# A change to a kernel

A Trainium2 kernel in raw Bass. Each change is traced through the code before it is run; then its result is given, and at the end why.

## The inputs

From the reference program:

~~~python
kernel_name = 'mk_prb_d2_jaxref_r8_8bfe52'
~~~

The reference program's inputs, by name, type and shape:

~~~text
L0_attn_x: float32 [4, 512, 128]
L0_attn_ln_g: float32 [128]
L0_attn_ln_b: float32 [128]
L0_attn_w_qkv: float32 [128, 384]
L0_attn_b_qkv: float32 [384]
L0_attn_w_gate: float32 [128, 128]
L0_attn_b_gate: float32 [128]
L0_attn_w_proj: float32 [128, 128]
L0_attn_b_proj: float32 [128]
L0_ffn_router_W: float32 [128, 8]
L0_ffn_router_b: float32 [8]
L0_ffn_ln_g: float32 [8, 128]
L0_ffn_ln_b: float32 [8, 128]
L0_ffn_W1: float32 [8, 128, 512]
L0_ffn_b1: float32 [8, 512]
L0_ffn_W2: float32 [8, 512, 128]
L0_ffn_b2: float32 [8, 128]
L1_attn_Wq: float32 [128, 128]
L1_attn_bq: float32 [128]
L1_attn_Wk: float32 [128, 128]
L1_attn_bk: float32 [128]
L1_attn_Wv: float32 [128, 128]
L1_attn_bv: float32 [128]
L1_attn_Wo: float32 [128, 128]
L1_attn_bo: float32 [128]
L1_attn_R: float32 [8, 8]
L1_ffn_wqkv: float32 [2, 128, 1536]
L1_ffn_q_scale: float32 [2, 64]
L1_ffn_k_scale: float32 [2, 64]
L1_ffn_wo: float32 [2, 512, 128]
L1_ffn_ln_g: float32 [2, 128]
L1_ffn_ln_b: float32 [2, 128]
L1_ffn_w1: float32 [2, 128, 682]
L1_ffn_b1: float32 [2, 682]
L1_ffn_w2: float32 [2, 341, 128]
L1_ffn_b2: float32 [2, 128]
~~~

## The kernel

This version passes the check below. Parts that the changes do not touch are left out, as marked.

~~~python
from contextlib import ExitStack
import concourse.bass as bass
from concourse import mybir
F32 = mybir.dt.float32
U32 = mybir.dt.uint32
ALU = mybir.AluOpType
ACT = mybir.ActivationFunctionType
AX_X = mybir.AxisListType.X
P = 128
B, N = 4, 512
T = N // P
U = 2
H0, D0 = 16, 8
HV = H0 * (D0 + 1)
E, FF = 8, 512
FC = FF // P
L, H1, D1, W = 2, 8, 64, 64
HP = H1 // 2
HID = 341
HC = [(0, 128), (128, 128), (256, 85)]
KEYS = P + W
EPS = 1e-5
QK_SCALE = 8.0
NEG = -1.0e30
C_ID, C_CAUSAL, C_HM, C_BAND, C_IOTA, C_MHALF, C_NHB = 0, 128, 256, 272, 464, 472, 488
NC = 616
NR, NCV = 1032, 68
# ... lines 28 to 52 left out
def build(nc, A, out):
    with ExitStack() as ctx:
        def sb(name, shape, dt=F32):
            return ctx.enter_context(nc.sbuf_tensor(name, shape, dt))
        def sem(name):
            return ctx.enter_context(nc.semaphore(name))
        def bc(ap, axis, n):
            v = ap.unsqueeze(axis)
            return v.broadcast_to(v.shape[:axis] + (n,) + v.shape[axis + 1:])
# ... lines 62 to 67 left out
        mhalf = cst[:, C_MHALF:C_MHALF + 16]
# ... lines 69 to 96 left out
        ring = sb("ring", [P, 2, FC * N])
# ... lines 98 to 109 left out
        gs = sb("gs", [P, U, T])
        den0 = sb("den0", [P, U, T, H0])
        ssq = sb("ssq", [P, U, 16])
        rn = sb("rn", [P, U, 16])
        mx = sb("mx", [P, U, 2, 2])
        nmx = sb("nmx", [P, U, 2, 2])
        rs = sb("rs", [P, U, 2, H1])
        rsi = sb("rsi", [P, U, H1])
        NA = 13056
        arena = sb("arena", [P, U, NA])
        def carve(sizes, at=0):
            got = {}
            for name, size in sizes:
                got[name] = arena[:, :, at:at + size]
                at += size
            assert at <= NA, at
            return got
        a0 = carve([("xhat", 512), ("xnT", 512), ("xnormT", 512), ("xhatT", 512), ("qkvg", 2048),
                    ("gn", 512), ("me", 1024), ("qk", 1024), ("vext", T * HV), ("qT", 512), ("kT", 512),
                    ("sT", 1024), ("att", 512), ("attT", 512), ("gT", 512), ("S", 3 * HV), ("xe", 1024)])
        a1 = carve([("kT", 2048), ("qT", 1024), ("v", 1536), ("qn", 1024), ("t1", 1024), ("t2", 1024),
                    ("sm", 768), ("P", 1024), ("PT", 1024), ("on", 512), ("oT", 512), ("hT", 512)])
        a2 = carve([("x1T", 512), ("qs", 512), ("ks", 512), ("sqq", 512), ("sqk", 512), ("qp", 512),
                    ("kp", 512), ("vt", 512), ("kve", HV), ("o1", 512), ("o1T", 512)])
        hid = a1["kT"][:, :, 0:1536]
        gg = a1["qn"]
        hn, hnT = a1["on"], a1["oT"]
        def tiles(ap, u, t):
            return ap[:, u, t * P:(t + 1) * P]
        ps = ctx.enter_context(nc.psum_tensor("ps", [P, 8, 512], F32))
        def bank(u, i):
            return ps[:, 4 * u + i, :]
        def cols(ap, t, w=P):
            return ap[:, t * w:(t + 1) * w]
# ... lines 144 to 150 left out
        def lsem(name):
            s = sem(name)
            loop_sems.append(s)
            return s
# ... lines 155 to 175 left out
        l1_num = lsem("l1_num"); l1_o = lsem("l1_o"); l1_oT_done = lsem("l1_oT_done")
        l1_oT = lsem("l1_oT"); l1_out = lsem("l1_out"); l1_bo = lsem("l1_bo"); x_l1 = lsem("x_l1")
        qk1_done = lsem("qk1_done"); sq_ready = lsem("sq_ready"); ss_ready = lsem("ss_ready")
        rn_ready = lsem("rn_ready"); normed = lsem("normed"); rot2_ready = lsem("rot2_ready")
        rotated = lsem("rotated"); v1_done = lsem("v1_done"); v1_ready = lsem("v1_ready")
        qkT1_done = lsem("qkT1_done"); qkT1_ready = lsem("qkT1_ready")
        scores1_done = lsem("scores1_done"); masked = lsem("masked"); exp_done = lsem("exp_done")
# ... lines 183 to 194 left out
        HD = D1 // 2
# ... lines 196 to 213 left out
            def _(pool):
                for i, name in enumerate(("WqT", "WkT", "WvT", "WoT")):
                    pool.dma_start(wl1[:, i, :], A[name]).then_inc(l1_loaded, 16)
                pool.dma_start(wqkv[:], A["L1_ffn_wqkv"].rearrange("l h n -> h l n")).then_inc(layers_loaded, 16)
                pool.dma_start(w1[:], A["L1_ffn_w1"].rearrange("l h n -> h l n")).then_inc(layers_loaded, 16)
                for l in range(L):
                    pool.dma_start(wo[:, l], A["L1_ffn_wo"][l].rearrange("(c p) h -> p c h", p=P)).then_inc(layers_loaded, 16)
                    for j, (c0, n) in enumerate(HC):
                        pool.dma_start(w2[0:n, l, j], A["L1_ffn_w2"][l][c0:c0 + n]).then_inc(layers_loaded, 16)
            @block.vector
            def _(dve):
                dve.wait_ge(small_loaded, 16 * 6)
                for l in range(L):
                    for c in range(2):
                        for q in range(2):
                            nc.vector.tensor_tensor(tabs[:, l, c, :, q, :], rot_raw[:, c, :, q, :],
                                                    bc(qksc[:, c, l, q, :], 1, T), ALU.mult)
                nc.vector.tensor_scalar(bl1[:], bl1_raw, D0 ** -0.5, None, ALU.mult)
                nc.vector.tensor_tensor(Rblk[:].rearrange("p (h d) -> p h d", h=H0), bc(R8, 1, H0),
                                        bc(headmask, 2, D0), ALU.mult).then_inc(tabs_made, 1)
                dve.wait_ge(tabs_made, 1)
# ... lines 235 to 238 left out
        SCORE, PTB, OB, PREP = (0, 1), (2, 3), (4, 5), (6, 7)
        SLOTS = HP * T
        def prep_index(l, t, u):
            return (l * T + t) * U + u
        def unit_index(l, s, u):
            return (l * SLOTS + s) * U + u
        def keys_of(t):
            return (t * P - W, (t + 1) * P, 0) if t else (0, P, W)
        with nc.Fori(0, B // U) as it:
            with nc.Block() as block:
                @block.sync
                def _(sp):
                    for u in range(U):
                        sp.dma_start(x[:, u], xv[:, bass.ds(it * U + u, 1)].rearrange("p b t d -> p (b t) d")).then_inc(x_loaded[u], 16)
                    for u in range(U):
                        sp.wait_ge(out_ready, u + 1)
                        sp.dma_start(ov[:, bass.ds(it * U + u, 1)].rearrange("p b t d -> p (b t) d"), x[:, u]).then_inc(out_stored, 16)
                    sp.wait_ge(out_stored, 16 * U)
                @block.gpsimd
                def _(pool):
                    g = nc.gpsimd
                    def rsqrt_var(n):
                        u = n % U
                        pool.wait_ge(var_ready, n + 1)
                        g.tensor_tensor(rstd[:, u], ve[:, u], mhalf[:, 0:T], ALU.pow).then_inc(rstd_ready, 1)
# ... lines 264 to 280 left out
                                            bc(tiles(a0["qT"], u, t), 1, H0), bc(headmask, 2, P),
# ... lines 282 to 296 left out
                    for u in range(U):
# ... lines 298 to 300 left out
                        g.tensor_copy(a2["kve"][:, u, P:HV], headmask).then_inc(zeros_ready, 1)
                        g.tensor_tensor(x[:, u], x[:, u], bc(bvo[:, 1, :], 1, T), ALU.add).then_inc(l1_bo, 1)
                    for u in range(U):
                        for i, (s, d) in enumerate((("qs", "sqq"), ("ks", "sqk"))):
                            pool.wait_ge(l1_qs, 2 * u + i + 1)
                            g.tensor_tensor(a2[d][:, u], a2[s][:, u], a2[s][:, u], ALU.mult).then_inc(l1_sq, 1)
                    def rsqrt_ss(pi):
                        pool.wait_ge(ss_ready, pi + 1)
                        g.tensor_tensor(rn[:, pi % U], ssq[:, pi % U], mhalf, ALU.pow).then_inc(rn_ready, 1)
                    def rotate2(l, t, u):
                        pi = prep_index(l, t, u)
                        pool.wait_ge(normed, pi + 1)
                        q = a1["qn"][:, u].rearrange("p (q h d) -> p q h d", q=2, h=H1)
                        o = a1["t2"][:, u].rearrange("p (q h d) -> p q h d", q=2, h=H1)
                        for a, b in ((0, HD), (HD, 0)):
                            last = g.tensor_tensor(o[:, :, :, a:a + HD], q[:, :, :, b:b + HD],
                                                   bc(tabs[:, l, 1, t, :, a:a + HD], 2, H1), ALU.mult)
                        last.then_inc(rot2_ready, 1)
                    pool.wait_ge(layers_loaded, N_LAYERS)
                    for l in range(L):
                        for t in range(T):
                            for u in range(U):
                                rsqrt_ss(prep_index(l, t, u))
                                rotate2(l, t, u)
                        for u in range(U):
                            pool.wait_ge(y_transposed, 2 + 4 * l + u + 1)
                            g.tensor_tensor(xn[:, u], xn[:, u], bc(b2l[:, l], 1, T), ALU.add).then_inc(y_b2, 1)
                        for u in range(U):
                            rsqrt_var(6 + 2 * l + u)
                @block.scalar
                def _(act):
# ... lines 332 to 369 left out
                    def shifted(inst, u):
                        act.wait_ge(y_transposed, inst + 1)
                        if inst < U:
                            a.activation(a2["x1T"][:, u], bank(u, 0), ACT.Copy)
                            act.wait_ge(zeros_ready, u + 1)
                        a.activation(a1["hT"][0:64, u], bank(u, 0)[0:64], ACT.Copy)
                        a.activation(a1["hT"][64:128, u, 1:N], bank(u, 0)[64:128, 0:N - 1], ACT.Copy).then_inc(hT_ready, 1)
# ... lines 377 to 383 left out
                    for u in range(U):
                        for i, name in enumerate(("qp", "kp")):
                            act.wait_ge(l1_feat, 2 * u + i + 1)
                            a.activation(a2[name][:, u], bank(u, i), ACT.Exp).then_inc(l1_exp, 1)
                    for u in range(U):
                        act.wait_ge(l1_oT_done, u + 1)
                        a.activation(a2["o1T"][:, u], bank(u, 1), ACT.Copy).then_inc(l1_oT, 1)
                    act.wait_ge(layers_loaded, N_LAYERS)
                    for l in range(L):
                        def squares(t, u):
                            pi = prep_index(l, t, u)
                            act.wait_ge(qk1_done, pi + 1)
                            a.activation(a1["t1"][:, u].rearrange("p (q c) -> p q c", q=2), ps[:, 6:8, :], ACT.Square).then_inc(sq_ready, 1)
                        def values(t, u):
                            pi = prep_index(l, t, u)
                            act.wait_ge(v1_done, pi + 1)
                            a.activation(a1["v"][:, u, (t % 3) * 512:(t % 3 + 1) * 512], ps[:, 6, :], ACT.Copy).then_inc(v1_ready, 1)
                        def qk_transposed(t, u):
                            pi = prep_index(l, t, u)
                            act.wait_ge(qkT1_done, 2 * pi + 1)
                            a.activation(a1["qT"][:, u, (t % 2) * 512:(t % 2 + 1) * 512], ps[:, 7, :], ACT.Copy).then_inc(qkT1_ready, 1)
                            act.wait_ge(qkT1_done, 2 * pi + 2)
                            kv = a1["kT"][:, u].rearrange("p (c k) -> p c k", c=HP)[:, :, t * P:(t + 1) * P]
                            a.activation(kv, ps[:, 6, :].rearrange("p (c k) -> p c k", c=HP), ACT.Copy).then_inc(qkT1_ready, 1)
                        def exps(s, u):
                            t, hp = s // HP, s % HP
                            ui = unit_index(l, s, u)
                            k0, k1, _ = keys_of(t)
                            n = k1 - k0
                            act.wait_ge(masked, ui + 1)
                            if s >= 2:
                                act.wait_ge(PT_done, ui - 3)
                            for i in range(2):
                                smv = a1["sm"][:, u].rearrange("p (r i k) -> p r i k", r=2, i=2)[:, s % 2, i, 0:n]
                                pv = a1["P"][:, u].rearrange("p (r i k) -> p r i k", r=2, i=2)[:, s % 2, i, 2 * P - n:2 * P]
                                last = a.activation(pv, smv, ACT.Exp, scale=QK_SCALE, bias=nmx[:, u, s % 2, i:i + 1],
                                                    accum_out=rs[:, u, t % 2, 2 * hp + i:2 * hp + i + 1])
                            last.then_inc(exp_done, 1)
                        def probs_moved(s):
                            u, t = 0, s // HP
                            ui = unit_index(l, s, u)
                            act.wait_ge(PT_done, ui + 1)
                            if s >= 2:
                                act.wait_ge(av_done, ui - 3)
                            b0 = 0 if t else 1
                            dst = a1["PT"][:, u, (s % 2) * 512:(s % 2 + 1) * 512].rearrange("p (i b k) -> p i b k", i=2, b=2)[:, :, b0:2]
                            a.activation(dst, ps[:, PTB[u], :].rearrange("p (i b k) -> p i b k", i=2, b=2)[:, :, b0:2], ACT.Copy).then_inc(PT_ready[0], 1)
                        squares(0, 0)
                        values(0, 0)
                        squares(0, 1)
                        values(0, 1)
                        qk_transposed(0, 0)
                        qk_transposed(0, 1)
                        for s in range(SLOTS + HP):
                            t1, ph = s // HP + 1, s % HP
                            if s < SLOTS:
                                exps(s, 0)
                            if 1 <= s <= SLOTS:
                                probs_moved(s - 1)
                            if s < SLOTS:
                                exps(s, 1)
                            if t1 < T:
                                if ph == 0:
                                    squares(t1, 0)
                                if ph == 1:
                                    values(t1, 0)
                                    squares(t1, 1)
                                if ph == 2:
                                    values(t1, 1)
                                    qk_transposed(t1, 0)
                                if ph == 3:
                                    qk_transposed(t1, 1)
                            if s >= 6 and ph == 2:
                                for u in range(U):
                                    pi = prep_index(l, (s - 6) // HP, u)
                                    act.wait_ge(oT_done, pi + 1)
                                    a.activation(a1["oT"][:, u], ps[:, PTB[u], :], ACT.Copy).then_inc(oT_ready, 1)
                        for u in range(U):
                            shifted(2 + 4 * l + u, u)
# ... lines 463 to 477 left out
                def _(dve):
                    v = nc.vector
                    steps = [0]
                    def step(ins):
                        steps[0] += 1
                        return ins.then_inc(dve_step, 1)
                    def settle():
                        dve.wait_ge(dve_step, steps[0])
                    def norm_stats(u, src):
                        for t in range(T):
                            last = v.bn_stats(stats[:, u, t], src(t))
                        step(last)
                        settle()
                        for t in range(T):
                            last = v.bn_aggr(mv[:, u, t], stats[:, u, t])
                        step(last)
                        settle()
                        v.tensor_scalar(ve[:, u], mv[:, u, :, 1], EPS, None, ALU.add).then_inc(var_ready, 1)
                    def norm_apply(n, u, dst, src, ready):
                        dve.wait_ge(rstd_ready, n + 1)
                        for t in range(T):
                            last = v.tensor_scalar(dst(t), src(t), mv[:, u, t, 0:1], rstd[:, u, t:t + 1], ALU.subtract, ALU.mult)
                        last.then_inc(ready, 1)
# ... lines 501 to 580 left out
                        v.tensor_tensor(a0["S"][:, u].rearrange("p (c h d) -> p c h d", c=3, h=H0),
                                        bank(u, 2)[:, 0:3 * HV].rearrange("p (c h d) -> p c h d", c=3, h=H0),
                                        bc(bc(headmask, 2, D0 + 1), 1, 3), ALU.mult).then_inc(state_ready, 1)
                    def attended(n):
                        t, u = n // U, n % U
                        dve.wait_ge(out0_done, 4 * n + 4)
                        o = bank(u, 2 + t // 2)[:, (t % 2) * HV:(t % 2 + 1) * HV].rearrange("p (h d) -> p h d", h=H0)
                        step(v.tensor_scalar(den0[:, u, t], o[:, :, D0], EPS, None, ALU.add))
                        settle()
                        step(v.reciprocal(den0[:, u, t], den0[:, u, t]))
                        settle()
                        v.tensor_tensor(tiles(a0["att"], u, t).rearrange("p (h d) -> p h d", h=H0), o[:, :, 0:D0],
                                        bc(den0[:, u, t], 2, D0), ALU.mult).then_inc(att_ready, 1)
# ... lines 594 to 659 left out
                    for l in range(L):
                        def sums(t, u):
                            pi = prep_index(l, t, u)
                            dve.wait_ge(sq_ready, pi + 1)
                            step(v.reduce_sum(ssq[:, u], a1["t1"][:, u].rearrange("p (g d) -> p g d", d=D1), AX_X))
                            settle()
                            v.tensor_scalar(ssq[:, u], ssq[:, u], 1e-24, None, ALU.max).then_inc(ss_ready, 1)
                        def normalise(t, u):
                            pi = prep_index(l, t, u)
                            dve.wait_ge(rn_ready, pi + 1)
                            v.tensor_tensor(a1["qn"][:, u].rearrange("p (g d) -> p g d", d=D1),
                                            ps[:, 6:8, :].rearrange("p q (h d) -> p (q h) d", d=D1),
                                            bc(rn[:, u], 2, D1), ALU.mult).then_inc(normed, 1)
                            dve.wait_ge(normed, pi + 1)
                            step(v.tensor_tensor(a1["t1"][:, u].rearrange("p (q h d) -> p q h d", q=2, h=H1),
                                                 a1["qn"][:, u].rearrange("p (q h d) -> p q h d", q=2, h=H1),
                                                 bc(tabs[:, l, 0, t], 2, H1), ALU.mult))
                        def rotate(t, u):
                            pi = prep_index(l, t, u)
                            settle()
                            dve.wait_ge(rot2_ready, pi + 1)
                            v.tensor_tensor(a1["t1"][:, u], a1["t1"][:, u], a1["t2"][:, u], ALU.add).then_inc(rotated, 1)
                        def mask_max(s, u):
                            t = s // HP
                            ui = unit_index(l, s, u)
                            k0, k1, b0 = keys_of(t)
                            n = k1 - k0
                            dve.wait_ge(scores1_done, ui + 1)
                            if s >= 2:
                                dve.wait_ge(exp_done, ui - 3)
                            for i in range(2):
                                smv = a1["sm"][:, u].rearrange("p (r i k) -> p r i k", r=2, i=2)[:, s % 2, i, 0:n]
                                last = v.tensor_tensor_reduce(out=smv, in0=ps[:, SCORE[i], 0:n],
                                                              in1=band[:, b0:b0 + n], scale=1.0, scalar=3 * NEG,
                                                              op0=ALU.add, op1=ALU.max, accum_out=mx[:, u, s % 2, i:i + 1])
                            step(last)
                            settle()
                            v.tensor_scalar(nmx[:, u, s % 2], mx[:, u, s % 2], -QK_SCALE, None, ALU.mult).then_inc(masked, 1)
                        def probs_moved(s):
                            u, t = 1, s // HP
                            ui = unit_index(l, s, u)
                            dve.wait_ge(PT_done, ui + 1)
                            if s >= 2:
                                dve.wait_ge(av_done, ui - 3)
                            b0 = 0 if t else 1
                            dst = a1["PT"][:, u, (s % 2) * 512:(s % 2 + 1) * 512].rearrange("p (i b k) -> p i b k", i=2, b=2)[:, :, b0:2]
                            v.tensor_copy(dst, ps[:, PTB[u], :].rearrange("p (i b k) -> p i b k", i=2, b=2)[:, :, b0:2]).then_inc(PT_ready[1], 1)
                        for u in range(U):
                            sums(0, u)
                            normalise(0, u)
                        for u in range(U):
                            rotate(0, u)
                        for s in range(SLOTS + HP):
                            t1, ph = s // HP + 1, s % HP
                            if s < SLOTS:
                                for u in range(U):
                                    mask_max(s, u)
                            if t1 < T and 1 <= ph < 3:
                                rotate(t1, ph - 1)
                            if t1 < T and ph < 2:
                                sums(t1, ph)
                            if 1 <= s <= SLOTS:
                                probs_moved(s - 1)
                            if t1 < T and ph < 2:
                                normalise(t1, ph)
                            if s >= 5 and ph == 1:
                                t = (s - 5) // HP
                                for u in range(U):
# ... lines 728 to 762 left out
                def _(pe):
                    mm = nc.tensor.matmul
                    def transpose(dst, src):
                        return nc.tensor.transpose(dst, src, ident)
# ... lines 767 to 801 left out
                    def scores0(i):
                        n, hg = i // 4, i % 4
                        t, u = n // U, n % U
                        if hg == 0:
                            pe.wait_ge(qexp_ready, n + 1)
                            pe.wait_ge(qkT_ready, 2 * u + 2)
                        before = i - 2 if hg >= 2 else i - 6
                        if before >= 0:
                            pe.wait_ge(sT_masked, before + 1)
                        mm(bank(u, hg % 2), tiles(a0["kT"], u, t), ring[:, n % 2, hg * 512:(hg + 1) * 512],
                           start=True, stop=True).then_inc(scores0_done, 1)
# ... lines 813 to 820 left out
                                mm(o, tiles(a0["qT"], u, t), a0["S"][:, u, (t - 1) * HV:t * HV], start=True, stop=False)
# ... lines 822 to 846 left out
                    def hidden(n):
                        u, e = n // E, n % E
                        pe.wait_ge(xe_ready, n + 1)
                        for f in range(FC):
                            hc = n * FC + f
                            if e or f >= 2:
                                pe.wait_ge(gelu_done, hc - 1)
                            mm(bank(u, hc % 2), W1[:, e, f * P:(f + 1) * P], a0["xe"][:, u, (e % 2) * N:(e % 2 + 1) * N],
                               start=True, stop=True).then_inc(h0_done, 1)
                    def expert_out(n):
                        u, e = n // E, n % E
                        pe.wait_ge(gelu_done, n * FC + FC)
                        if e >= 2:
                            pe.wait_ge(y_added, n - 1)
                        elif e == 1:
                            pe.wait_ge(x_base, u + 1)
                        for t in range(T):
                            for f in range(FC):
                                last = mm(cols(bank(u, 2 + (e + 1) % 2), t), ring[:, n % 2, f * N + t * P:f * N + (t + 1) * P],
                                          W2[:, e, f, :], start=(f == 0), stop=(f == FC - 1))
                        last.then_inc(y0_done, 1)
# ... lines 868 to 873 left out
                    def transpose_state(u):
                        for t in range(T):
                            last = transpose(cols(bank(u, 0), t), xn[:, u, t])
                        last.then_inc(y_transposed, 1)
# ... lines 878 to 920 left out
                    for l in range(L):
# ... lines 922 to 924 left out
                        def project_qk(t, u):
                            pi = prep_index(l, t, u)
                            if u:
                                pe.wait_ge(v1_ready, pi)
                                pe.wait_ge(normed, pi)
                            elif t:
                                pe.wait_ge(qkT1_ready, 2 * pi)
                            for i in range(2):
                                last = mm(ps[:, PREP[i], :], tiles(a1["hT"], u, t), wqkv[:, l, i * 512:(i + 1) * 512], start=True, stop=True)
                            last.then_inc(qk1_done, 1)
                        def project_v(t, u):
                            pi = prep_index(l, t, u)
                            pe.wait_ge(normed, pi + 1)
                            mm(ps[:, 6, :], tiles(a1["hT"], u, t), wqkv[:, l, 1024:1536], start=True, stop=True).then_inc(v1_done, 1)
                        def transpose_qk(t, u):
                            pi = prep_index(l, t, u)
                            pe.wait_ge(rotated, pi + 1)
                            for i, bk in enumerate((7, 6)):
                                if u:
                                    pe.wait_ge(qkT1_ready, 2 * pi - 1 + i)
                                elif i == 0:
                                    pe.wait_ge(normed, pi + 2)
                                else:
                                    pe.wait_ge(v1_ready, pi + 2)
                                for c in range(HP):
                                    last = transpose(cols(ps[:, bk, :], c), a1["t1"][:, u, i * 512 + c * P:i * 512 + (c + 1) * P])
                                last.then_inc(qkT1_done, 1)
                        def scores(s, u):
                            t, hp = s // HP, s % HP
                            ui = unit_index(l, s, u)
                            k0, k1, _ = keys_of(t)
                            pe.wait_ge(qkT1_ready, 2 * prep_index(l, t, u) + 2)
                            if s or u:
                                pe.wait_ge(masked, ui)
                            for i in range(2):
                                r = slice(64 * i, 64 * i + 64)
                                last = mm(ps[:, SCORE[i], 0:k1 - k0],
                                          a1["qT"][r, u, (t % 2) * 512 + hp * P:(t % 2) * 512 + (hp + 1) * P],
                                          a1["kT"][r, u, hp * N + k0:hp * N + k1], start=True, stop=True)
                            last.then_inc(scores1_done, 1)
                        def transpose_probs(s, u):
                            t = s // HP
                            ui = unit_index(l, s, u)
                            if s:
                                pe.wait_ge(PT_ready[u], l * SLOTS + s)
                            if s >= 7 and s % HP == 3:
                                pe.wait_ge(y_updated, prep_index(l, (s - 7) // HP, u) + 1)
                            if s >= 6 and s % HP == 2:
                                pe.wait_ge(oT_ready, prep_index(l, (s - 6) // HP, u) + 1)
                            pe.wait_ge(exp_done, ui + 1)
                            for i in range(2):
                                for b in range(0 if t else 1, 2):
                                    src = a1["P"][:, u, ((s % 2) * 2 + i) * 256 + b * P:((s % 2) * 2 + i) * 256 + (b + 1) * P]
                                    last = transpose(cols(ps[:, PTB[u], :], 2 * i + b), src)
                            last.then_inc(PT_done, 1)
                        def weigh_values(s, u):
                            t, hp = s // HP, s % HP
                            ui = unit_index(l, s, u)
                            pe.wait_ge(PT_ready[u], l * SLOTS + s + 1)
                            if hp == 0 and t:
                                pe.wait_ge(o_normed, prep_index(l, t - 1, u) + 1)
                            for i in range(2):
                                h = 2 * hp + i
                                for b in range(0 if t else 1, 2):
                                    vs = (t - 1 + b) % 3
                                    last = mm(ps[:, OB[u], h * D1:(h + 1) * D1],
                                              a1["PT"][:, u, (s % 2) * 512 + (2 * i + b) * P:(s % 2) * 512 + (2 * i + b + 1) * P],
                                              a1["v"][:, u, vs * 512 + h * D1:vs * 512 + (h + 1) * D1],
                                              start=(b == 0 or t == 0), stop=(b == 1))
                            last.then_inc(av_done, 1)
# ... lines 995 to 1000 left out
                        for s in range(SLOTS + HP):
                            t1, ph = s // HP + 1, s % HP
                            for u in range(U):
                                if s < SLOTS:
                                    scores(s, u)
                                if 1 <= s <= SLOTS:
                                    transpose_probs(s - 1, u)
                                if t1 < T:
                                    if (ph, u) == (0, 1):
                                        project_qk(t1, 0)
                                    if (ph, u) == (1, 0):
                                        project_v(t1, 0)
                                    if (ph, u) == (1, 1):
                                        project_qk(t1, 1)
                                    if (ph, u) == (2, 0):
                                        project_v(t1, 1)
                                    if (ph, u) == (2, 1):
                                        transpose_qk(t1, 0)
                                    if (ph, u) == (3, 0):
                                        transpose_qk(t1, 1)
                                if 2 <= s <= SLOTS + 1:
                                    weigh_values(s - 2, u)
                            if s >= 6 and ph == 2:
                                for u in range(U):
                                    pi = prep_index(l, (s - 6) // HP, u)
                                    pe.wait_ge(o_normed, pi + 1)
                                    pe.wait_ge(PT_ready[u], l * SLOTS + min(s, SLOTS))
                                    for c in range(HP):
                                        last = transpose(cols(ps[:, PTB[u], :], c), a1["on"][:, u, c * P:(c + 1) * P])
# ... lines 1030 to 1076 left out
_INS = ["L0_attn_w_qkv", "L0_attn_w_gate", "L0_attn_w_proj", "L0_attn_b_proj", "L0_ffn_router_W", "L0_ffn_W1",
        "L0_ffn_W2", "L0_ffn_b2", "L1_attn_R", "L1_ffn_wqkv", "L1_ffn_wo", "L1_ffn_w1", "L1_ffn_w2"]
def kernel(**inputs):
# ... lines 1080 to 1103 left out
    for name, a in arrays.items():
        A[name] = nc.dram_tensor(f"in_{name}", a.shape, mybir.dt.from_np(a.dtype), kind="ExternalInput").ap()
        feed[f"in_{name}"] = a
    out = nc.dram_tensor("out", (B, N, P), F32, kind="ExternalOutput").ap()
# ... lines 1108 to 1111 left out
~~~

## The check

Each version is built for the chip and then run in the instruction-level simulator with its race detector on. The run must end, and the outputs must be finite and agree with the reference within bounds. A version can fail by a data race, a semaphore race, a deadlock, NaN or inf, wrong values, a read of memory that it has not written, or a refusal by the build. The simulator fills memory that was never written with NaN and refuses most reads of bytes that still belong to an earlier tile.

## Change 1, to the kernel above

~~~diff
--- before.py
+++ after.py
@@ -110,7 +110,7 @@
         gs = sb("gs", [P, U, T])
         den0 = sb("den0", [P, U, T, H0])
         ssq = sb("ssq", [P, U, 16])
-        rn = sb("rn", [P, U, 16])
+        rn = sb("rn", [P, U, 2, 16])
         mx = sb("mx", [P, U, 2, 2])
         nmx = sb("nmx", [P, U, 2, 2])
         rs = sb("rs", [P, U, 2, H1])
@@ -176,7 +176,7 @@
         l1_num = lsem("l1_num"); l1_o = lsem("l1_o"); l1_oT_done = lsem("l1_oT_done")
         l1_oT = lsem("l1_oT"); l1_out = lsem("l1_out"); l1_bo = lsem("l1_bo"); x_l1 = lsem("x_l1")
         qk1_done = lsem("qk1_done"); sq_ready = lsem("sq_ready"); ss_ready = lsem("ss_ready")
-        rn_ready = lsem("rn_ready"); normed = lsem("normed"); rot2_ready = lsem("rot2_ready")
+        rn_ready = lsem("rn_ready"); raw_ready = lsem("raw_ready"); rot_sum = lsem("rot_sum"); rot2_ready = lsem("rot2_ready")
         rotated = lsem("rotated"); v1_done = lsem("v1_done"); v1_ready = lsem("v1_ready")
         qkT1_done = lsem("qkT1_done"); qkT1_ready = lsem("qkT1_ready")
         scores1_done = lsem("scores1_done"); masked = lsem("masked"); exp_done = lsem("exp_done")
@@ -304,24 +304,32 @@
                         for i, (s, d) in enumerate((("qs", "sqq"), ("ks", "sqk"))):
                             pool.wait_ge(l1_qs, 2 * u + i + 1)
                             g.tensor_tensor(a2[d][:, u], a2[s][:, u], a2[s][:, u], ALU.mult).then_inc(l1_sq, 1)
-                    def rsqrt_ss(pi):
-                        pool.wait_ge(ss_ready, pi + 1)
-                        g.tensor_tensor(rn[:, pi % U], ssq[:, pi % U], mhalf, ALU.pow).then_inc(rn_ready, 1)
                     def rotate2(l, t, u):
-                        pi = prep_index(l, t, u)
-                        pool.wait_ge(normed, pi + 1)
+                        pool.wait_ge(raw_ready, prep_index(l, t, u) + 1)
                         q = a1["qn"][:, u].rearrange("p (q h d) -> p q h d", q=2, h=H1)
                         o = a1["t2"][:, u].rearrange("p (q h d) -> p q h d", q=2, h=H1)
                         for a, b in ((0, HD), (HD, 0)):
                             last = g.tensor_tensor(o[:, :, :, a:a + HD], q[:, :, :, b:b + HD],
                                                    bc(tabs[:, l, 1, t, :, a:a + HD], 2, H1), ALU.mult)
                         last.then_inc(rot2_ready, 1)
+                    def inverse_norms(l, t, u):
+                        pool.wait_ge(ss_ready, prep_index(l, t, u) + 1)
+                        g.tensor_tensor(rn[:, u, t % 2], ssq[:, u], mhalf, ALU.pow).then_inc(rn_ready, 1)
+                    def scale_k(l, t, u):
+                        pi = prep_index(l, t, u)
+                        pool.wait_ge(rot_sum, pi + 1)
+                        pool.wait_ge(rn_ready, pi + 1)
+                        k = a1["t1"][:, u, 512:1024].rearrange("p (h d) -> p h d", h=H1)
+                        g.tensor_tensor(k, k, bc(rn[:, u, t % 2, H1:16], 2, D1), ALU.mult).then_inc(rotated, 1)
                     pool.wait_ge(layers_loaded, N_LAYERS)
                     for l in range(L):
                         for t in range(T):
-                            for u in range(U):
-                                rsqrt_ss(prep_index(l, t, u))
-                                rotate2(l, t, u)
+                            rotate2(l, t, 0)
+                            inverse_norms(l, t, 0)
+                            rotate2(l, t, 1)
+                            scale_k(l, t, 0)
+                            inverse_norms(l, t, 1)
+                            scale_k(l, t, 1)
                         for u in range(U):
                             pool.wait_ge(y_transposed, 2 + 4 * l + u + 1)
                             g.tensor_tensor(xn[:, u], xn[:, u], bc(b2l[:, l], 1, T), ALU.add).then_inc(y_b2, 1)
@@ -390,10 +398,19 @@
                         a.activation(a2["o1T"][:, u], bank(u, 1), ACT.Copy).then_inc(l1_oT, 1)
                     act.wait_ge(layers_loaded, N_LAYERS)
                     for l in range(L):
+                        def raw(t, u):
+                            pi = prep_index(l, t, u)
+                            act.wait_ge(qk1_done, pi + 1)
+                            if t:
+                                act.wait_ge(rot2_ready, pi - 1)
+                                act.wait_ge(rot_sum, pi - 1)
+                            a.activation(a1["qn"][:, u].rearrange("p (q c) -> p q c", q=2), ps[:, 6:8, :], ACT.Copy).then_inc(raw_ready, 1)
                         def squares(t, u):
                             pi = prep_index(l, t, u)
-                            act.wait_ge(qk1_done, pi + 1)
-                            a.activation(a1["t1"][:, u].rearrange("p (q c) -> p q c", q=2), ps[:, 6:8, :], ACT.Square).then_inc(sq_ready, 1)
+                            act.wait_ge(raw_ready, pi + 1)
+                            if t:
+                                act.wait_ge(qkT1_done, 2 * pi - 2)
+                            a.activation(a1["t1"][:, u], a1["qn"][:, u], ACT.Square).then_inc(sq_ready, 1)
                         def values(t, u):
                             pi = prep_index(l, t, u)
                             act.wait_ge(v1_done, pi + 1)
@@ -416,7 +433,8 @@
                             for i in range(2):
                                 smv = a1["sm"][:, u].rearrange("p (r i k) -> p r i k", r=2, i=2)[:, s % 2, i, 0:n]
                                 pv = a1["P"][:, u].rearrange("p (r i k) -> p r i k", r=2, i=2)[:, s % 2, i, 2 * P - n:2 * P]
-                                last = a.activation(pv, smv, ACT.Exp, scale=QK_SCALE, bias=nmx[:, u, s % 2, i:i + 1],
+                                last = a.activation(pv, smv, ACT.Exp, scale=rn[:, u, t % 2, 2 * hp + i:2 * hp + i + 1],
+                                                    bias=nmx[:, u, s % 2, i:i + 1],
                                                     accum_out=rs[:, u, t % 2, 2 * hp + i:2 * hp + i + 1])
                             last.then_inc(exp_done, 1)
                         def probs_moved(s):
@@ -428,10 +446,10 @@
                             b0 = 0 if t else 1
                             dst = a1["PT"][:, u, (s % 2) * 512:(s % 2 + 1) * 512].rearrange("p (i b k) -> p i b k", i=2, b=2)[:, :, b0:2]
                             a.activation(dst, ps[:, PTB[u], :].rearrange("p (i b k) -> p i b k", i=2, b=2)[:, :, b0:2], ACT.Copy).then_inc(PT_ready[0], 1)
-                        squares(0, 0)
-                        values(0, 0)
-                        squares(0, 1)
-                        values(0, 1)
+                        for u in range(U):
+                            raw(0, u)
+                            squares(0, u)
+                            values(0, u)
                         qk_transposed(0, 0)
                         qk_transposed(0, 1)
                         for s in range(SLOTS + HP):
@@ -440,17 +458,17 @@
                                 exps(s, 0)
                             if 1 <= s <= SLOTS:
                                 probs_moved(s - 1)
+                            if t1 < T:
+                                if ph < 2:
+                                    raw(t1, ph)
+                                if ph == 3:
+                                    qk_transposed(t1, 0)
                             if s < SLOTS:
                                 exps(s, 1)
                             if t1 < T:
-                                if ph == 0:
-                                    squares(t1, 0)
-                                if ph == 1:
-                                    values(t1, 0)
-                                    squares(t1, 1)
-                                if ph == 2:
-                                    values(t1, 1)
-                                    qk_transposed(t1, 0)
+                                if ph < 2:
+                                    squares(t1, ph)
+                                    values(t1, ph)
                                 if ph == 3:
                                     qk_transposed(t1, 1)
                             if s >= 6 and ph == 2:
@@ -663,22 +681,17 @@
                             dve.wait_ge(sq_ready, pi + 1)
                             step(v.reduce_sum(ssq[:, u], a1["t1"][:, u].rearrange("p (g d) -> p g d", d=D1), AX_X))
                             settle()
-                            v.tensor_scalar(ssq[:, u], ssq[:, u], 1e-24, None, ALU.max).then_inc(ss_ready, 1)
-                        def normalise(t, u):
-                            pi = prep_index(l, t, u)
-                            dve.wait_ge(rn_ready, pi + 1)
-                            v.tensor_tensor(a1["qn"][:, u].rearrange("p (g d) -> p g d", d=D1),
-                                            ps[:, 6:8, :].rearrange("p q (h d) -> p (q h) d", d=D1),
-                                            bc(rn[:, u], 2, D1), ALU.mult).then_inc(normed, 1)
-                            dve.wait_ge(normed, pi + 1)
+                            v.tensor_scalar(ssq[:, u, 0:H1], ssq[:, u, 0:H1], 1e-24, QK_SCALE ** -2, ALU.max, ALU.mult)
+                            v.tensor_scalar(ssq[:, u, H1:16], ssq[:, u, H1:16], 1e-24, None, ALU.max).then_inc(ss_ready, 1)
+                        def rotate1(t, u):
+                            dve.wait_ge(raw_ready, prep_index(l, t, u) + 1)
                             step(v.tensor_tensor(a1["t1"][:, u].rearrange("p (q h d) -> p q h d", q=2, h=H1),
                                                  a1["qn"][:, u].rearrange("p (q h d) -> p q h d", q=2, h=H1),
                                                  bc(tabs[:, l, 0, t], 2, H1), ALU.mult))
                         def rotate(t, u):
-                            pi = prep_index(l, t, u)
+                            dve.wait_ge(rot2_ready, prep_index(l, t, u) + 1)
                             settle()
-                            dve.wait_ge(rot2_ready, pi + 1)
-                            v.tensor_tensor(a1["t1"][:, u], a1["t1"][:, u], a1["t2"][:, u], ALU.add).then_inc(rotated, 1)
+                            v.tensor_tensor(a1["t1"][:, u], a1["t1"][:, u], a1["t2"][:, u], ALU.add).then_inc(rot_sum, 1)
                         def mask_max(s, u):
                             t = s // HP
                             ui = unit_index(l, s, u)
@@ -687,6 +700,8 @@
                             dve.wait_ge(scores1_done, ui + 1)
                             if s >= 2:
                                 dve.wait_ge(exp_done, ui - 3)
+                            if s % HP == 0:
+                                dve.wait_ge(rn_ready, prep_index(l, t, u) + 1)
                             for i in range(2):
                                 smv = a1["sm"][:, u].rearrange("p (r i k) -> p r i k", r=2, i=2)[:, s % 2, i, 0:n]
                                 last = v.tensor_tensor_reduce(out=smv, in0=ps[:, SCORE[i], 0:n],
@@ -694,7 +709,9 @@
                                                               op0=ALU.add, op1=ALU.max, accum_out=mx[:, u, s % 2, i:i + 1])
                             step(last)
                             settle()
-                            v.tensor_scalar(nmx[:, u, s % 2], mx[:, u, s % 2], -QK_SCALE, None, ALU.mult).then_inc(masked, 1)
+                            hp = s % HP
+                            v.scalar_tensor_tensor(out=nmx[:, u, s % 2], in0=mx[:, u, s % 2], scalar=-1.0,
+                                                   in1=rn[:, u, t % 2, 2 * hp:2 * hp + 2], op0=ALU.mult, op1=ALU.mult).then_inc(masked, 1)
                         def probs_moved(s):
                             u, t = 1, s // HP
                             ui = unit_index(l, s, u)
@@ -706,22 +723,24 @@
                             v.tensor_copy(dst, ps[:, PTB[u], :].rearrange("p (i b k) -> p i b k", i=2, b=2)[:, :, b0:2]).then_inc(PT_ready[1], 1)
                         for u in range(U):
                             sums(0, u)
-                            normalise(0, u)
+                            rotate1(0, u)
                         for u in range(U):
                             rotate(0, u)
                         for s in range(SLOTS + HP):
                             t1, ph = s // HP + 1, s % HP
                             if s < SLOTS:
-                                for u in range(U):
-                                    mask_max(s, u)
-                            if t1 < T and 1 <= ph < 3:
-                                rotate(t1, ph - 1)
-                            if t1 < T and ph < 2:
-                                sums(t1, ph)
+                                mask_max(s, 0)
+                            if t1 < T:
+                                if 1 <= ph <= 2:
+                                    sums(t1, ph - 1)
+                                if ph >= 2:
+                                    rotate(t1, ph - 2)
+                            if s < SLOTS:
+                                mask_max(s, 1)
                             if 1 <= s <= SLOTS:
                                 probs_moved(s - 1)
-                            if t1 < T and ph < 2:
-                                normalise(t1, ph)
+                            if t1 < T and 1 <= ph <= 2:
+                                rotate1(t1, ph - 1)
                             if s >= 5 and ph == 1:
                                 t = (s - 5) // HP
                                 for u in range(U):
@@ -926,7 +945,6 @@
                             pi = prep_index(l, t, u)
                             if u:
                                 pe.wait_ge(v1_ready, pi)
-                                pe.wait_ge(normed, pi)
                             elif t:
                                 pe.wait_ge(qkT1_ready, 2 * pi)
                             for i in range(2):
@@ -934,7 +952,7 @@
                             last.then_inc(qk1_done, 1)
                         def project_v(t, u):
                             pi = prep_index(l, t, u)
-                            pe.wait_ge(normed, pi + 1)
+                            pe.wait_ge(raw_ready, pi + 1)
                             mm(ps[:, 6, :], tiles(a1["hT"], u, t), wqkv[:, l, 1024:1536], start=True, stop=True).then_inc(v1_done, 1)
                         def transpose_qk(t, u):
                             pi = prep_index(l, t, u)
@@ -942,10 +960,10 @@
                             for i, bk in enumerate((7, 6)):
                                 if u:
                                     pe.wait_ge(qkT1_ready, 2 * pi - 1 + i)
-                                elif i == 0:
-                                    pe.wait_ge(normed, pi + 2)
+                                elif i == 1:
+                                    pe.wait_ge(v1_ready, pi + 2)
                                 else:
-                                    pe.wait_ge(v1_ready, pi + 2)
+                                    pe.wait_ge(raw_ready, pi + 2)
                                 for c in range(HP):
                                     last = transpose(cols(ps[:, bk, :], c), a1["t1"][:, u, i * 512 + c * P:i * 512 + (c + 1) * P])
                                 last.then_inc(qkT1_done, 1)
@@ -1006,18 +1024,10 @@
                                 if 1 <= s <= SLOTS:
                                     transpose_probs(s - 1, u)
                                 if t1 < T:
-                                    if (ph, u) == (0, 1):
-                                        project_qk(t1, 0)
-                                    if (ph, u) == (1, 0):
-                                        project_v(t1, 0)
-                                    if (ph, u) == (1, 1):
-                                        project_qk(t1, 1)
-                                    if (ph, u) == (2, 0):
-                                        project_v(t1, 1)
-                                    if (ph, u) == (2, 1):
-                                        transpose_qk(t1, 0)
-                                    if (ph, u) == (3, 0):
-                                        transpose_qk(t1, 1)
+                                    if ph < 2:
+                                        (project_qk, project_v)[u](t1, ph)
+                                    if ph == 3:
+                                        transpose_qk(t1, u)
                                 if 2 <= s <= SLOTS + 1:
                                     weigh_values(s - 2, u)
                             if s >= 6 and ph == 2:
~~~

### Trace

1. Hunks in order.
 - `rn` grows to `[P, U, 2, 16]`, 128 bytes per `u`.
 - Semaphore `normed` goes; `raw_ready` and `rot_sum` come.
 - Pool: `rsqrt_ss` becomes `inverse_norms`, `scale_k` is new, `rotate2` waits on `raw_ready`.
 - ACT: `raw` copies PSUM banks 6 and 7 into `qn`; `squares` reads `qn`; `exps` takes its scale from `rn`; `raw`, `squares`, `values` and `qk_transposed` change place in the slot loop.
 - DVE: `sums` scales q's half; `rotate1` replaces `normalise`; `rotate` increments `rot_sum`; `mask_max` waits on `rn_ready` and multiplies by `rn`; the slot loop is reordered.
 - PE: waits change in `project_qk`, `project_v`, `transpose_qk`; projections move to phases 0 and 1, transposes to phase 3.

2. `rn` slots. `inverse_norms(t, u)` writes slot `t % 2`, last read for `t - 2`. It follows `ss_ready`, which follows `sq_ready`. For t=2, `squares(2, 0)` stands in ACT's s=4, after all the `exps` of s=0..3, and DVE's `sums(2, 0)` at s=5 follows every `mask_max` of t=0. The double buffer holds. For the first read, `mask_max` waits `rn_ready >= prep_index + 1` at `s % HP == 0`, and `exps` follows through `masked`.

3. `ssq` reuse. Could `sums(t+1, u)` overwrite it while Pool reads? DVE passed the `rn_ready` wait of `mask_max(t * HP, u)` beforehand, so Pool has finished.

4. `qn`, `t1`, `t2`. `raw(t, u)` waits `rot2_ready >= pi - 1` and `rot_sum >= pi - 1`; with pi=4 that is 3, the count after pi=2, the same u. Both `rotate2` and `rotate1` of the older tile are then done. `squares` waits `qkT1_done >= 2 * pi - 2` = 6, the two transposes of pi=2. `rotate2` overwrites `t2` only after that `raw`. `scale_k` works in place on `t1` after `rot_sum`, and `transpose_qk` waits on `rotated`, which Pool alone now raises. These chains close.

5. PSUM banks 6 and 7. `project_v` overwrites bank 6 after `raw_ready >= pi + 1`. `project_qk(t, 1)` waits `v1_ready >= pi`, and ACT's `values` stands behind `raw`, so bank 7 is read too. `transpose_qk(t, 0)` waits `raw_ready >= pi + 2` for bank 7 and `v1_ready >= pi + 2` for bank 6. DVE no longer reads them. No bank is shared at once here.

6. Operands. The scale in `exps` is a `[P, 1]` fp32 SBUF operand; the Trainium skill's ScalarE page allows a per-partition scale. The new Pool multiply touches SBUF only, as the PSUM page demands of GpSimd. `mx` and `rn` in `scalar_tensor_tensor` are both SBUF with shape `[P, 2]`.

7. Does the new order hang? At s=0 PE issues `scores(0, 0)`, `project_qk(1, 0)`, `scores(0, 1)`, `project_v(1, 0)`; the last waits `raw_ready >= 3`, which ACT gives after `exps(0, 0)`. At s=3 `transpose_qk(1, 1)` needs rotated 4, from `rotate(1, 1)` at DVE's s=3, before `mask_max(3, 1)`; and qkT1_ready 5, from `qk_transposed(1, 0)`, which ACT places before `exps(3, 1)`. Pool reaches each wait in turn. No cycle shows.

8. The `v` buffer has three slots: `(t % 3) * 512`. The placement of `values` moved one phase earlier, so its slot reuse needs a check. `values(3, u)` writes slot 0, the rows of t=0. Who reads slot 0 last? `weigh_values` uses `vs = (t - 1 + b) % 3`; for t=1, b=0 that is slot 0. The last such unit is s'=7 (t=1, hp=3), issued by PE at s=9 through `weigh_values(s - 2, u)`.

9. Before the change, `values(3, 0)` stood in ACT's s=9 after `exps(9, 1)`, which needs `scores(9, 1)`, issued by PE after `weigh_values(7, 0)`. Likewise `values(3, 1)` at s=10 stood after `exps(10, 1)`. That program order was the only protection; `values` waits on nothing but `v1_done`.

10. After the change, u=0. `values(3, 0)` sits in ACT's s=8 after `exps(8, 1)` and needs `v1_done >= 7`, from `project_v(3, 0)` in PE's s=8, u=1. PE's s=9, u=0 then runs `scores(9, 0)`, `transpose_probs(8, 0)`, `project_qk(3, 1)`, `weigh_values(7, 0)`. `project_qk(3, 1)` has pi=7 and waits `v1_ready >= 7`, exactly the increment of `values(3, 0)` (the eighth index from 0 is pi=7, so pi=6 gives count 7). Thus slot 0 of u=0 always holds t=3's values when heads 6 and 7 of t=1 read it. The access is ordered, but the numbers are wrong.

11. u=1. PE's s=9, u=1 runs `scores(9, 1)`, `transpose_probs(8, 1)`, `project_v(3, 1)`, `weigh_values(7, 1)`. ACT's s=9 runs `exps(9, 1)`, `squares(3, 1)`, `values(3, 1)`. The copy waits `v1_done >= 8`, raised by `project_v(3, 1)`, which stands before the reading matmuls. `weigh_values(7, 1)` waits only `PT_ready[1] >= l * SLOTS + 8`, met by DVE's `probs_moved(7)` at s=8; hp=3 adds no `o_normed` wait. Does any other ACT wait cover it? `squares(3, 1)` waits `qkT1_done >= 12`, from t=2's transposes, at PE's s=7. `exps(9, 1)` waits `PT_done >= 16` and `masked`, both satisfied before that matmul. So the ACT write of `a1["v"][:, 1, 0:512]` and the PE read of its columns 384 to 511 have no order in either direction.

12. The left-out parts do not enter this: every line between `project_v(3, 1)` and `weigh_values(7, 1)`, and ACT's s=9 body, is printed.

13. Weighing. The u=0 overwrite at t=1 gives wrong values on every schedule, but they show only in the final comparison. The unordered pair for u=1 exists on every run, in layer 0 already, and the race detector meets it during the run. The forecast is a data race on slot 0 of `v`, between ACT's `values(3, 1)` and PE's `weigh_values(7, 1)`.

Verdict before the run: it fails with a data race (chance of passing: 4 in 100).

### Result

The version failed with a data race.

~~~text
RaceCondition: Single-core race (core 0)
WRITE(arena) without proper synchronization with prior op READ(arena) which is PE instruction #887, but this WRITE is only synchronized with PE instructions through #886.
Prior Instruction I-3877 :  PE Matmult wait:S[PT_ready_dve]>=8 out=[dt.float32@ps_set+2944:[[4096, 128], [1, 64]]] in=[dt.float32@arena_set+16512:[[26112, 128], [1, 64]], dt.float32@arena_set+23040:[[26112, 128], [1, 128]]] start_tensor_calc=True stop_tensor_calc=False tile_size=(128, 128) tile_position=(0, 0) 
Current Instruction I-819 : ACT Activation wait:S[v1_done]>=8 out=[dt.float32@arena_set+16128:[[26112, 128], [1, 512]]] in=[dt.float32@ps_set+3072:[[4096, 128], [1, 512]], 0, 1, 0] func=ActivationFunctionType.Copy  update:S[v1_ready]++1
~~~

## Trying a fix

Steps 10 and 11 found it. Removing u=1's 13056, offset 16128 is 3072, `v` slot 0; 16512 is its column 384, head 6, read after `PT_ready_dve` 8. Waiting in `values` would deadlock u=0 through `project_qk(3, 1)`; a fourth slot cures both.

~~~diff
--- before.py
+++ after.py
@@ -128,6 +128,6 @@
                     ("gn", 512), ("me", 1024), ("qk", 1024), ("vext", T * HV), ("qT", 512), ("kT", 512),
                     ("sT", 1024), ("att", 512), ("attT", 512), ("gT", 512), ("S", 3 * HV), ("xe", 1024)])
-        a1 = carve([("kT", 2048), ("qT", 1024), ("v", 1536), ("qn", 1024), ("t1", 1024), ("t2", 1024),
-                    ("sm", 768), ("P", 1024), ("PT", 1024), ("on", 512), ("oT", 512), ("hT", 512)])
+        a1 = carve([("kT", 2048), ("qT", 1024), ("v", 2048), ("on", 512), ("t1", 1024), ("t2", 1024),
+                    ("sm", 768), ("P", 1024), ("PT", 1024), ("qn", 1024), ("hT", 512), ("oT", 512)])
         a2 = carve([("x1T", 512), ("qs", 512), ("ks", 512), ("sqq", 512), ("sqk", 512), ("qp", 512),
                     ("kp", 512), ("vt", 512), ("kve", HV), ("o1", 512), ("o1T", 512)])
@@ -415,5 +415,5 @@
                             pi = prep_index(l, t, u)
                             act.wait_ge(v1_done, pi + 1)
-                            a.activation(a1["v"][:, u, (t % 3) * 512:(t % 3 + 1) * 512], ps[:, 6, :], ACT.Copy).then_inc(v1_ready, 1)
+                            a.activation(a1["v"][:, u, t * 512:(t + 1) * 512], ps[:, 6, :], ACT.Copy).then_inc(v1_ready, 1)
                         def qk_transposed(t, u):
                             pi = prep_index(l, t, u)
@@ -1005,5 +1005,5 @@
                                 h = 2 * hp + i
                                 for b in range(0 if t else 1, 2):
-                                    vs = (t - 1 + b) % 3
+                                    vs = t - 1 + b
                                     last = mm(ps[:, OB[u], h * D1:(h + 1) * D1],
                                               a1["PT"][:, u, (s % 2) * 512 + (2 * i + b) * P:(s % 2) * 512 + (2 * i + b + 1) * P],
~~~

Each of the four tiles owns a `v` slot, so no slot is rewritten within a layer and no wait is added. The carve totals 12544, within 13056; `hT`, `t1` through `PT` keep their offsets. The risk is aliasing: `qn`, `on` and `oT` move over old `a0` and `a2` ranges. Their first writes follow PE work that likely closes those uses. Left-out lines may still hold an unordered use, but a pass is expected. Chance of passing: 86 in 100.

The patched version passed the check.

The run confirms that four slots of `v`, with the order of PE left as the change made it, pass in the simulator; the patched version was not run on a chip. The patch cures both overwrites and adds no wait. It gives up 512 columns of `arena` per `u`. The run does not test the move of `qn`, `on` and `oT` apart from the fourth slot. The forecast leaves out that slot 3 of `v` itself now lies over the last 144 columns of `o1` and the first 368 of `o1T`, which `qn` covered before.

## Why change 1 failed

The rule comes from the message: a write must be ordered after the earlier read. A wait that an instruction ahead of that read can meet does not cover it.

Before the change, `project_v(t1, 1)` stood at `(2, 0)`, `s = 10`, after the read. For `u = 0`, `exps(9, 1)` came before the copy and depended, through `masked`, on `scores(9, 1)`, behind `weigh_values(7, 0)`.

A chip would be harmed (not run): by the code, `u = 0` reads `t = 3`'s values in order.

The trace in hindsight. The forecast was right, and step 11 decided it. Step 9 is false in "That program order was the only protection": for `u = 1` the old `project_v(3, 1)` stood at `s = 10`, after `weigh_values(7, 1)` at `s = 9`, so `v1_done >= 8` itself ordered the copy. Only `u = 0` leaned on `exps(9, 1)`. Step 10's second fault, wrong values for `u = 0`, recounts correctly, and the patched version does not have it. The first result stops at the race, so it settles neither step 10 nor the hang question of step 7. The patched version keeps the order and the waits of the change and passes, which bears step 7 out in the simulator. Step 7 skips a link in "needs rotated 4, from `rotate(1, 1)`": `rotate(1, 1)` raises `rot_sum`, and Pool's `scale_k(1, 1)` then raises `rotated`. Step 12 set the left-out lines aside correctly.

To carry over. When a producer is moved earlier in a software pipeline with rotating slots, recheck the last reader of the slot it overwrites: whether some wait ahead of the write can be met only once that read is done, directly or through a chain, and whether the read still comes before the write.
